# A change to a kernel

A Trainium2 kernel in raw Bass. Each change is traced through the code before it is run; then its result is given, and at the end why.

## The inputs

From the reference program:

~~~python
kernel_name = 'mk_metaformer_d1_conv_nhwc256_r4_6ef7ac'
~~~

The reference program's inputs, by name, type and shape:

~~~text
x: float32 [4, 48, 48, 64]
L0_conv_W_qkv: float32 [64, 192]
L0_conv_b_qkv: float32 [192]
L0_conv_W_proj: float32 [64, 64]
L0_conv_b_proj: float32 [64]
L0_ffn_router_w: float32 [8, 64]
L0_ffn_w1: float32 [8, 682, 64]
L0_ffn_w2: float32 [8, 64, 682]
L0_ffn_w3: float32 [8, 682, 64]
~~~

## The kernel

This version passes the check below. Parts that the changes do not touch are left out, as marked.

~~~python
from contextlib import ExitStack
import numpy as np
import concourse.bass as bass
from concourse import mybir
F32 = mybir.dt.float32
BF16 = mybir.dt.bfloat16
U32 = mybir.dt.uint32
U16 = mybir.dt.uint16
I32 = mybir.dt.int32
ALU = mybir.AluOpType
ACT = mybir.ActivationFunctionType
AX = mybir.AxisListType.X
P = 128
BATCH, SIDE, C = 4, 48, 64
HEADS, HD = 8, 8
WIN, DIL, SHIFT = 8, 2, 4
N = WIN * WIN
TOKENS = BATCH * SIDE * SIDE
TILES = TOKENS // P
PER_IMAGE = SIDE * SIDE // N
G = 4
GROUPS = TILES // G
QKV = 3 * C
E, H = 8, 682
FULL = H // P
REST = H - FULL * P
CHUNKS = FULL + 1
assert CHUNKS == 6
WCOLS = CHUNKS * P
RING = 4
HELD = 3
SLOTS = 384
SUB = SLOTS // P
REGION = TOKENS + SLOTS
MAX_TILES = 2 * TOKENS // SLOTS + E
ROW = C + 2
# ... lines 37 to 42 left out
LAG_SCORE, LAG_MAX, LAG_PT, LAG_PV, LAG_PROJ = 4, 4, 5, 5, 8
GT = G * P
FILL_GROUPS = 5
DRAIN_GROUPS = 4
LAST_UNMASKED = FILL_GROUPS + E - 1
assert (LAST_UNMASKED + 1) * G == MASK_TILE + LAG_SCORE
FIRST_TILES = 5 * G
K_IDENT, K_ROPE, K_SUM, K_PARITY, K_VMASK, K_IOTA, K_BASE = 0, 128, 256, 384, 386, 388, 396
# ... lines 51 to 55 left out
def build(nc, x_win, x_res, w_qkv, w_proj, router, w13, w2, kf, kb, tok_id, pad_rows, out):
    ctx = ExitStack()
    with ctx:
        def sb(name, shape, dt=F32):
            return ctx.enter_context(nc.sbuf_tensor(name, shape, dt))
        def sem(name):
            return ctx.enter_context(nc.semaphore(name))
        rows_dram = nc.dram_tensor("expert_rows", (E * REGION, ROW), U32, kind="Internal").ap()
        x_all = sb("x_all", [P, TILES, C])
        res_all = sb("res_all", [P, TILES, C])
        wqkv_sb = sb("wqkv_sb", [P, W_COLS])
        wproj_sb = sb("wproj_sb", [C + 1, C])
# ... lines 68 to 73 left out
        ident = consts[:, K_IDENT:K_IDENT + P]
        rope_q = consts[:, K_ROPE:K_ROPE + N]
        rope_k = consts[:, K_ROPE + N:K_ROPE + 2 * N]
        sum_twins = consts[:, K_SUM:K_SUM + P]
        parity = consts[:, K_PARITY:K_PARITY + 2]
        v_mask = consts[:, K_VMASK:K_VMASK + 2]
# ... lines 80 to 86 left out
        ln1_mean = sb("ln1_mean", [P, G])
        ln1_c = sb("ln1_c", [P, G, C])
        ln1_sq = sb("ln1_sq", [P, G, C])
# ... lines 90 to 92 left out
        xn = sb("xn", [P, G, 2, C])
        xt = sb("xt", [P, GT])
# ... lines 95 to 101 stand in the diff
        rden = sb("rden", [P, G, HEADS])
        att = sb("att", [P, G, C])
        att_t = sb("att_t", [C + 1, GT])
        ln2_sum = sb("ln2_sum", [P, G])
        ln2_mean = sb("ln2_mean", [P, G])
        ln2_c = sb("ln2_c", [P, G, C])
        ln2_sq = sb("ln2_sq", [P, G, C])
        ln2_var = sb("ln2_var", [P, G])
        ln2_vare = sb("ln2_vare", [P, G])
# ... lines 111 to 118 stand in the diff
        top_if = sb("top_if", [P, G, 2])
        top_d = sb("top_d", [P, G, E])
        top_e = sb("top_e", [P, G, E])
# ... lines 122 to 128 left out
        counted = sb("counted", [P, E], BF16)
        group_sum = sb("group_sum", [P, E])
# ... lines 131 to 137 stand in the diff
        til_s = sb("til_s", [P, E], I32)
        til_f = sb("til_f", [P, E])
# ... lines 140 to 155 left out
        y_out = sb("y_out", [P, SUB, C])
        banks = ctx.enter_context(nc.psum_tensor("bank", [P, 8, 512], F32))
# ... lines 158 to 165 stand in the diff
        ps_k = ps_v = ps[6]
        ps_xt = ps_q = ps_sum = ps[7]
        ps_ot = ps[7][0:C, :]
        ps_cnt = ps[1][:, 0:E]
        ps_h = [ps[2 * r][:, 0:SLOTS] for r in range(RING)]
        ps_g = [ps[2 * r + 1][:, 0:SLOTS] for r in range(RING)]
# ... lines 172 to 178 stand in the diff
        s_dummy = sem("dummy_rows_stored")
        w_in, wr_in, we_in = sem("w_qkv_in"), sem("w_proj_and_router_in"), sem("expert_weights_in")
        init_s = sem("init_done")
        s_bias, s_biased = sem("v_bias_projected"), sem("proj_bias_done")
        s1sum, s1mean, s1c, s1sq, s1var, s1vare, s1rstd, s1xn = [sem("ln1_" + n) for n in ("sum", "mean", "c", "sq", "var", "vare", "rstd", "xn")]
        s_xt, s_xtc = sem("xt_ps"), sem("xt_sb")
        s_qk, s_qst, s_kst = sem("q_and_k_ps"), sem("q_rope_done"), sem("k_rope_done")
        s_sum, s_kbd, s_rows0 = sem("k_sum_ps"), sem("k_bd_done"), sem("first_score_rows_ps")
        s_v, s_vbd = sem("v_ps"), sem("v_bd_done")
        s_score, s_max, s_sub, s_exp = sem("score_ps"), sem("max_done"), sem("sub_done"), sem("exp_done")
        s_pt, s_ptc = sem("pt_ps"), sem("pt_sb")
        s_pv, s_rden, s_att = sem("pv_ps"), sem("rden_done"), sem("att_done")
        s_ot, s_otc = sem("ot_ps"), sem("ot_sb")
        s_proj, s_t = sem("proj_ps"), sem("t_done")
# ... lines 193 to 205 stand in the diff
        s_h, s_silu, s_hid = sem("h_and_g_ps"), sem("silu_done"), sem("hid_done")
        s_yc, s_yodd, s_ytsb, s_yt = sem("y_ps"), sem("y_odd_half_sb"), sem("y_sum_sb"), sem("yt_ps")
        s_yout = [sem(f"y_out_{c}") for c in range(SUB)]
        s_added = [sem(f"y_added_{c}") for c in range(SUB)]
        s_kept = sem("meta_kept")
        out_v = out[0:TOKENS, :].rearrange("(t p) c -> p t c", p=P)
        block = ctx.enter_context(nc.Block())
        def groups(eng, body):
# ... lines 214 to 226 stand in the diff
            return bass.ds(nc.s_assert_within(tg, 0, TILES - G, skip_runtime_bounds_check_because="the loops step through whole groups"), G)
        def after(eng, s, t, back, scale=1):
            v = (t - back + 1) * scale if scale != 1 else t - back + 1
            if not isinstance(v, int):
# ... lines 231 to 236 stand in the diff
        def _(sp):
            sp.dma_start(x_all[:, 0:FIRST_TILES, :], x_win[:, 0:FIRST_TILES, :]).then_inc(x_in, 16)
            sp.dma_start(consts[:], kf).then_inc(c_in, 16)
            sp.dma_start(wqkv_sb[:], w_qkv).then_inc(w_in, 16)
            for dst, src in ((constb[:].bitcast(U16), kb), (tok_sb[:], tok_id), (pad_sb[:], pad_rows)):
                sp.dma_start(dst, src).then_inc(cb_in, 16)
            for dst, src in ((wproj_sb[:], w_proj), (router_sb[:], router)):
                sp.dma_start(dst, src).then_inc(wr_in, 16)
            sp.dma_start(res_all[:, 0:FIRST_TILES, :], x_res[:, 0:FIRST_TILES, :]).then_inc(res_in, 16)
            sp.dma_start(x_all[:, FIRST_TILES:, :], x_win[:, FIRST_TILES:, :]).then_inc(rest_in, 16)
            sp.dma_start(res_all[:, FIRST_TILES:, :], x_res[:, FIRST_TILES:, :]).then_inc(rest_in, 16)
            sp.dma_start(w2_sb[:], w2).then_inc(we_in, 16)
# ... lines 249 to 255 stand in the diff
                    sp.dma_start(out_v[:, tiles_of(tg), :], res_all[:, tiles_of(tg), :]).then_inc(s_tout, 16)
            groups(sp, body)
            sp.wait_ge(s_tile, 2)
            for e in range(E):
                at = sp.value_load(padrow_i[0:1, e:e + 1], min_val=e * REGION, max_val=e * REGION + TOKENS)
# ... lines 261 to 267 stand in the diff
                with sp.Fori(start, end) as n:
                    row0 = nc.s_assert_within((n - start) * SLOTS + e * REGION, e * REGION, e * REGION + TOKENS,
                                              skip_runtime_bounds_check_because="an expert's tiles hold at most all tokens")
                    sp.wait_ge(s_x2, n + 1)
                    sp.wait_ge(s_kept, n + 1)
                    tile_rows = rows_dram[bass.ds(row0, SLOTS), :].rearrange("(c p) r -> p c r", p=P)
                    sp.dma_start(xin[:, :, 0:C], tile_rows[:, :, 0:C]).then_inc(s_xin, 16)
                    sp.dma_start(xin[:, :, C:C + ROW], tile_rows).then_inc(s_xin, 16)
# ... lines 276 to 285 left out
        def _(pe):
# ... lines 287 to 289 left out
            def scores(tg, pair_no, masked):
                after(pe, s_qst, tg, -(G - 1))
                after(pe, s_kbd, tg, -(G - 1))
                after(pe, s_sub, tg + 2 * pair_no + 1, G)
# ... lines 294 to 302 stand in the diff
                        pe.matmul(ps[2 * pair_no + x], ident_b, mask_b.unsqueeze(1).to_broadcast([P, HEADS, N]), start=True, stop=False)
                head_rows(pair_no, 0, not masked).then_inc(s_rows0, 2)
# ... lines 305 to 314 left out
            def scores_rest(tg, pair_no, masked):
                after(pe, s_rows0, tg + 2 * pair_no, -1)
                hold(pe)
                head_rows(pair_no, 1, not masked).then_inc(s_score, 2)
            def turn_probs(t, jt, spare=0):
                after(pe, s_ptc, t, 1)
                hold(pe)
                for _ in range(spare):
                    pe.matmul(ps_pt, ident_b, mask_b.unsqueeze(1).to_broadcast([P, HEADS, N]), start=True, stop=True)
                after(pe, s_exp, t, 0)
                hold(pe)
# ... lines 326 to 332 stand in the diff
                    after(pe, s_att, t - G, -(G - 1))
                hold(pe)
                for pr in range(4):
# ... lines 336 to 344 stand in the diff
                    pe.matmul(ps_bias, wqkv_sb[0:C, W_VBIAS:W_VBIAS + 1], wproj_sb[0:C, :], start=True, stop=True).then_inc(s_bias, 1)
                early = isinstance(b, int) and b < LAG_PROJ
                if isinstance(b, int) and b == LAG_PROJ:
# ... lines 348 to 354 left out
                if ok(b):
                    after(pe, s1xn, b, -(G - 1))
                    after(pe, s_kbd, b - G, -(G - 1))
                    hold(pe)
# ... lines 359 to 384 stand in the diff
                    after(pe, s_kbd, b - G, -(G - 1))
                    hold(pe)
                    for g in range(G):
# ... lines 388 to 400 stand in the diff
                    hold(pe)
# ... lines 402 to 423 stand in the diff
                    after(pe, s_kst, b, -(G - 1))
                    after(pe, s_qst, b, -(G - 1))
                    hold(pe)
                    pe.matmul(ps_sum, sum_twins, k_st[:], start=True, stop=True).then_inc(s_sum, G)
                    for w in range(2 * G):
                        for half in range(2):
                            own = slice(half * C, (half + 1) * C)
# ... lines 431 to 437 stand in the diff
            pe.matmul(ps_cnt, ones_b, counted[:], start=True, stop=True).then_inc(s_cnt, 1)
            def turn_rows(n):
# ... lines 440 to 445 left out
            def hidden(n, e, c):
                q = n * CHUNKS + c
                if c == 0:
# ... lines 449 to 457 stand in the diff
                if c < FULL:
                    pe.matmul(ps_h[c % RING], w13_sb[0:C, e, c, :], xs[0:C, :], start=True, stop=True)
                    pe.matmul(ps_g[c % RING], w13_sb[C:2 * C, e, c, :], xs[C:2 * C, :], start=True, stop=True).then_inc(s_h, 1)
                else:
                    half = SLOTS // 2
                    pe.matmul(ps_h[c % RING][:, 0:half], w13_sb[0:C, e, c, :], xs[0:C, 0:half], start=True, stop=True)
                    pe.matmul(ps_g[c % RING][:, 0:half], w13_sb[C:2 * C, e, c, :], xs[C:2 * C, half:], start=True, stop=True).then_inc(s_h, 1)
# ... lines 465 to 472 left out
            def turn_y(k, hid_free):
                pe.wait_ge(s_ytsb, k + 1)
                pe.wait_ge(s_hid, hid_free)
                hold(pe)
                for c in range(SUB):
                    mm = pe.transpose(ps_yt[c], y_t[:, c * P:(c + 1) * P], ident[0:C, 0:C])
                mm.then_inc(s_yt, 1)
# ... lines 480 to 482 left out
            for e in range(E):
                end = pe.value_load(ends_i[0:1, e:e + 1], min_val=e + 1, max_val=MAX_TILES)
# ... lines 485 to 493 stand in the diff
            turn_y(start, start * CHUNKS + HELD)
        @block.scalar
        def _(act):
            act.wait_ge(c_in, 16)
            act.wait_ge(init_s, 2)
            def normalize1(tg):
# ... lines 500 to 502 left out
                for g in range(G):
                    mm = act.activation(xn[:, g, :, :], ln1_c[:, g, :].unsqueeze(1).to_broadcast([P, 2, C]), ACT.Copy, scale=ln1_rstd[:, g:g + 1])
                mm.then_inc(s1xn, G)
            def normalize2(tg):
# ... lines 507 to 513 stand in the diff
            def keep_turned(t, jt):
                after(act, s_pt, t, 0)
                after(act, s_pv, t, 2)
                act.activation(pt[:, jt % 2, :, :], ps_pt[:, :], ACT.Copy).then_inc(s_ptc, 1)
            def exponent(t, jt):
# ... lines 519 to 564 stand in the diff
                    after(act, s_log, route, -(G - 1))
                    after(act, s_idx, route, 1)
# ... lines 567 to 589 stand in the diff
                act.wait_ge(s_x2, n + 2)
                act.activation(xs[:], ps_x, ACT.Copy).then_inc(s_xs, 1)
# ... lines 592 to 611 left out
        def _(dve):
# ... lines 613 to 617 left out
            def ln1_total(tg):
                after(dve, s1mean, tg, 1)
                dve.reduce_sum(ln1_sum[:], x_all[:, tiles_of(tg), :], AX).then_inc(s1sum, G)
            def ln1_average(tg):
# ... lines 622 to 627 stand in the diff
            def ln1_variance(tg):
                after(dve, s1var, tg, -(G - 1))
                after(dve, s1rstd, tg, 1)
                dve.tensor_scalar(ln1_vare[:], ln1_var[:], 1.0 / C, EPS_C, ALU.mult, ALU.add).then_inc(s1vare, G)
            def ln2_total(tg):
                after(dve, s_t, tg, -(G - 1))
                dve.reduce_sum(ln2_sum[:], res_all[:, tiles_of(tg), :], AX).then_inc(s2sum, G)
            def ln2_average(tg):
# ... lines 636 to 641 stand in the diff
            def ln2_variance(tg):
                after(dve, s2var, tg, -(G - 1))
                after(dve, s2rstd, tg, 1)
                dve.tensor_scalar(ln2_vare[:], ln2_var[:], 1.0 / C, EPS_T, ALU.mult, ALU.add).then_inc(s2vare, G)
# ... lines 646 to 701 left out
            def soften(t, jt):
                after(dve, s_score, t, 0)
                unit, k = jt // 2 * 2, jt % 2 * 2 * P
                sc = banks[:, unit:unit + 2, k:k + 2 * P].rearrange("p x (h k) -> p x h k", k=N)
                top_s = smax[:, jt % 2, :].rearrange("p (x h) -> p x h", x=2)
                dve.reduce_max(top_s, sc, AX).then_inc(s_max, 1)
                after(dve, s_max, t, 0)
                after(dve, s_pt, t, 2)
                dve.tensor_tensor(probs[:, jt % 2, :, :].rearrange("p (x h) k -> p x h k", x=2), sc,
                                  top_s.unsqueeze(3).to_broadcast([P, 2, HEADS // 2, N]), ALU.subtract).then_inc(s_sub, 1)
            def rotate(tg, src, dst, which, table, s_done, s_read, last_read):
                after(dve, s_qk, tg, -(G - 1))
                after(dve, s_read, last_read, -(G - 1))
                dve.scalar_tensor_tensor(out=dst[:].rearrange("p (w n) -> p w n", n=N), in0=src.rearrange("p (w n) -> p w n", n=N),
                                         scalar=wqkv_sb[:, W_BIAS + which:W_BIAS + which + 1],
                                         in1=table.unsqueeze(1).to_broadcast([P, 2 * G, N]), op0=ALU.add, op1=ALU.mult).then_inc(s_done, G)
            dve.wait_ge(x_in, 16)
            ln1_total(0)
# ... lines 720 to 733 stand in the diff
                if isinstance(b, int) and b == LAG_PROJ:
                    dve.wait_ge(res_in, 16)
# ... lines 736 to 798 stand in the diff
            dve.wait_ge(s_cnt, 1)
            dve.tensor_copy(cnt_f[:], ps_cnt).then_inc(s_tstep, 1)
            dve.wait_ge(s_tstep, 1)
            dve.tensor_scalar(til_f[:], cnt_f[:], float(SLOTS - 1), None, ALU.add).then_inc(s_tstep, 1)
            dve.tensor_tensor(padrow_f[:], cnt_f[:], region_base, ALU.add).then_inc(s_tstep, 1)
# ... lines 804 to 855 left out
            for e in range(E):
                end = dve.value_load(ends_i[0:1, e:e + 1], min_val=e + 1, max_val=MAX_TILES)
                with dve.Fori(start, end) as n:
                    for c in range(CHUNKS):
# ... lines 860 to 866 left out
                        mm.then_inc(s_hid, 1)
# ... lines 868 to 873 left out
        def _(pool):
# ... lines 875 to 931 stand in the diff
                    pool.wait_ge(s_yout[c], k + 1)
                    if isinstance(k, int):
                        after(pool, s_added[c], k, 1, 16)
                    hold(pool)
                    pool.indirect_dma_start(out, bass.IndirectOffsetOnAxis(ap=token[:, c:c + 1], axis=0),
                                            y_out[:, c, :], None, compute_op=ALU.add).then_inc(s_added[c], 16)
            pool.wait_ge(s_tout, 16 * GROUPS)
# ... lines 939 to 941 left out
            pool.wait_ge(s_tile, 2)
# ... lines 943 to 948 stand in the diff
def window_order():
    n_side = SIDE // (WIN * DIL)
    wins, masked = [], []
# ... lines 952 to 997 left out
def kernel(x, L0_conv_W_qkv, L0_conv_b_qkv, L0_conv_W_proj, L0_conv_b_proj, L0_ffn_router_w, L0_ffn_w1, L0_ffn_w2, L0_ffn_w3):
# ... lines 999 to 1005 left out
    for which, w in enumerate((w1, w3)):
# ... lines 1007 to 1019 left out
    for which in range(2):
# ... lines 1021 to 1037 left out
    rows = np.asarray(r.results[0]["out"])
# ... lines 1039 to 1041 left out
~~~

## The check

Each version is built for the chip and then run in the instruction-level simulator with its race detector on. The run must end, and the outputs must be finite and agree with the reference within bounds. A version can fail by a data race, a semaphore race, a deadlock, NaN or inf, wrong values, a read of memory that it has not written, or a refusal by the build. The simulator fills memory that was never written with NaN and refuses most reads of bytes that still belong to an earlier tile.

## Change 1, to the kernel above

~~~diff
--- before.py
+++ after.py
@@ -95,7 +95,7 @@
         q_st = sb("q_st", [P, GT])
         k_st = sb("k_st", [P, GT])
         k_bd = sb("k_bd", [P, 2, GT])
-        v_bd = sb("v_bd", [P, G, 2, 4, 18])
+        v_bd = sb("v_bd", [P, 2, G, 2, 4, 18])
         smax = sb("smax", [P, 2, HEADS])
         probs = sb("probs", [P, 2, HEADS, N])
         pt = sb("pt", [P, 2, 4, P])
@@ -111,8 +111,7 @@
         ln2_rstd = sb("ln2_rstd", [P, G])
         xn2 = sb("xn2", [P, G, C])
         xn2_t = sb("xn2_t", [P, 2, P])
-        xkeep = sb("xkeep", [P, G, C])
-        rows = sb("rows", [P, G, 2, ROW], U32)
+        rows = sb("rows", [P, 2, G, 2, ROW], U32)
         logits = sb("logits", [P, G, E])
         top = sb("top", [P, G, E])
         top_i = sb("top_i", [P, G, E], U32)
@@ -131,7 +130,7 @@
         place = sb("place", [P, G, E])
         place2 = sb("place2", [P, G, 2, E])
         slot_f = sb("slot_f", [P, G, 2])
-        slot_u = sb("slot_u", [P, G, 2], U32)
+        slot_u = sb("slot_u", [P, 2, G, 2], U32)
         cnt_f = sb("cnt_f", [P, E])
         cnt_i = sb("cnt_i", [P, E], I32)
         til_i = sb("til_i", [P, E], I32)
@@ -158,8 +157,8 @@
         ps = [banks[:, i, :] for i in range(8)]
         ps_proj = ps[0][:, 0:G * C]
         ps_log = ps[1][:, 0:G * E]
-        ps_xn2t = ps[2][:, 0:2 * P]
-        ps_pos = ps[3][:, 0:G * E]
+        ps_xn2t = ps[6][:, 0:2 * P]
+        ps_pos = ps[6][:, 2 * P:2 * P + G * E]
         ps_bias = ps[3][C:C + 1, 0:C]
         ps_pt = ps[4]
         ps_pv = ps[5][:, 0:G * 72]
@@ -172,7 +171,7 @@
         rest = banks[:, 2 * (FULL % RING):2 * (FULL % RING) + 2, 0:SLOTS // 2]
         ps_x = ps_h[2]
         ps_y = ps_h[3]
-        ps_yt = [ps[7][:, c * C:(c + 1) * C] for c in range(SUB)]
+        ps_yt = [ps_g[2][:, c * C:(c + 1) * C] for c in range(SUB)]
         c_in, cb_in = sem("float_consts_in"), sem("other_consts_in")
         x_in, res_in, rest_in = sem("first_x_in"), sem("first_residual_in"), sem("rest_in")
         s_half = sem("minus_half_set")
@@ -193,13 +192,12 @@
         s_tout = sem("t_stored")
         s2sum, s2mean, s2c, s2sq, s2var, s2vare, s2rstd, s2xn = [sem("ln2_" + n) for n in ("sum", "mean", "c", "sq", "var", "vare", "rstd", "xn")]
         s_x2t, s_x2tc, s_log, s_logc = sem("xn2t_ps"), sem("xn2t_sb"), sem("logits_ps"), sem("logits_sb")
-        s_keep = sem("xn2_kept")
         s_max8, s_idx, s_idxf, s_topd, s_tope = sem("max8"), sem("idx8"), sem("idx_f"), sem("top_d"), sem("top_e")
         s_z, s_gden, s_grec, s_gates = sem("z_two"), sem("gate_den"), sem("gate_rec"), sem("gates_done")
         s_chosen, s_members, s_gsum, s_counted, s_tstep = sem("chosen_done"), sem("members_done"), sem("group_sum"), sem("counted_done"), sem("tile_count_step")
         s_pos, s_place, s_place2, s_slotf, s_slotu = sem("pos_ps"), sem("place"), sem("place2"), sem("slot_f"), sem("slot_u")
         s_rows, s_meta = sem("rows_done"), sem("rows_meta")
-        s_scat = sem("rows_scattered")
+        s_scat = [sem("rows_scattered_" + n) for n in ("even", "odd")]
         s_pad = sem("pads_stored")
         s_cnt, s_tile = sem("count_ps"), sem("tile_counts")
         s_xin, s_x2, s_xs = sem("xin_in"), sem("x_ps"), sem("xs_sb")
@@ -214,13 +212,14 @@
             def ok(t):
                 return not isinstance(t, int) or 0 <= t < TILES
             for g in range(FILL_GROUPS):
-                body(g * G, ok, False)
-            with eng.Fori(FILL_GROUPS * G, (LAST_UNMASKED + 1) * G, G) as b:
-                body(b, ok, False)
-            with eng.Fori((LAST_UNMASKED + 1) * G, TILES - G, G) as b:
-                body(b, ok, True)
+                body(g * G, ok, False, g % 2)
+            for lo, hi, masked in ((FILL_GROUPS, LAST_UNMASKED + 1, False), (LAST_UNMASKED + 1, GROUPS - 1, True)):
+                assert (hi - lo) % 2 == 0
+                with eng.Fori(lo * G, hi * G, 2 * G) as b:
+                    body(b, ok, masked, lo % 2)
+                    body(b + G, ok, masked, (lo + 1) % 2)
             for g in range(GROUPS - 1, GROUPS + DRAIN_GROUPS):
-                body(g * G, ok, True)
+                body(g * G, ok, True, g % 2)
         def tiles_of(tg):
             if isinstance(tg, int):
                 return bass.ds(tg, G)
@@ -231,6 +230,10 @@
                 eng.wait_ge(s, v)
             elif v > 0:
                 eng.wait_ge(s, min(v, TILES * scale))
+        def landed(eng, tg, k):
+            v = (tg - k * G) * 16 + 2 * G * 16
+            if not isinstance(v, int) or v > 0:
+                eng.wait_ge(s_scat[k], v)
         def hold(eng):
             eng.nop(nofuse=True)
         @block.sync
@@ -249,7 +252,7 @@
             sp.dma_start(w13_sb[:], w13).then_inc(we_in, 16)
             sp.wait_ge(x_in, 16)
             sp.dma_start(out[TOKENS:TOKENS + SLOTS, :].rearrange("(c p) d -> p c d", p=P), x_all[:, 0:SUB, :]).then_inc(s_dummy, 16)
-            def body(b, ok, masked):
+            def body(b, ok, masked, par):
                 tg = b - 2 * G
                 if ok(tg):
                     after(sp, s_t, tg, -(G - 1))
@@ -261,7 +264,8 @@
                 sp.dma_start(rows_dram[bass.ds(at, SLOTS), :].rearrange("(c p) r -> p c r", p=P),
                              pad_sb[:]).then_inc(s_pad, 16)
             sp.wait_ge(s_pad, 16 * E)
-            sp.wait_ge(s_scat, 16 * 2 * TILES)
+            for k in range(2):
+                sp.wait_ge(s_scat[k], 16 * TILES)
             start = 0
             for e in range(E):
                 end = sp.value_load(ends_i[0:1, e:e + 1], min_val=e + 1, max_val=MAX_TILES)
@@ -294,9 +298,6 @@
                 if pair_no == 0:
                     after(pe, s_t, tg - 2 * G, -(G - 1))
                     after(pe, s_logc, tg - 3 * G, -(G - 1))
-                else:
-                    after(pe, s_x2tc, tg - 2 * G, -(G - 1))
-                    after(pe, s_place, tg - 3 * G, -(G - 1))
                 hold(pe)
                 if masked:
                     for x in range(2):
@@ -326,7 +327,7 @@
                 for pr in range(4):
                     mm = pe.transpose(ps_pt[:, pr * P:(pr + 1) * P], probs[:, jt % 2, 2 * pr:2 * pr + 2, :], ident)
                 mm.then_inc(s_pt, 1)
-            def weigh_values(t, jt):
+            def weigh_values(t, jt, vpar):
                 after(pe, s_ptc, t, 0)
                 after(pe, s_vbd, t - jt, -(G - 1))
                 if jt == 0:
@@ -336,9 +337,9 @@
                     for w in range(2):
                         mm = pe.matmul(ps_pv[w * N:(w + 1) * N, jt * 72 + pr * 18:jt * 72 + (pr + 1) * 18],
                                        pt[:, jt % 2, pr % 2 * 2 + pr // 2, w * N:(w + 1) * N],
-                                       v_bd[:, jt, w, pr, :], start=True, stop=True)
+                                       v_bd[:, vpar, jt, w, pr, :], start=True, stop=True)
                 mm.then_inc(s_pv, 1)
-            def body(b, ok, masked):
+            def body(b, ok, masked, par):
                 att_g, out_g, route, send = b - G, b - 2 * G, b - 3 * G, b - 4 * G
                 if isinstance(b, int) and b == G:
                     pe.wait_ge(wr_in, 32)
@@ -359,26 +360,23 @@
                     for g in range(G):
                         mm = pe.transpose(ps_xt[:, g * P:(g + 1) * P], xn[:, g, :, :], ident)
                     mm.then_inc(s_xt, G)
+                if ok(b - LAG_PV):
+                    weigh_values(b - LAG_PV, 3, par)
+                if ok(att_g):
+                    if isinstance(b, int) and b == G:
+                        pe.wait_ge(s_biased, 1)
+                    scores(att_g, 1, masked)
+                    turn_probs(att_g, 0, 0 if early else 2)
+                    scores_rest(att_g, 1, masked)
                 if ok(send):
                     after(pe, s_members, send, -(G - 1))
                     pe.wait_ge(s_counted, send + G)
-                    after(pe, s_sub, b - LAG_PT, 0)
+                    after(pe, s_vbd, att_g, -(G - 1))
                     hold(pe)
                     pe.matmul(ps_pos, tri_b, members[:], start=True, stop=False)
                     for g in range(1, G):
                         pe.matmul(ps_pos[:, g * E:G * E], ones_b, members[:, 0:G - g, :], start=False, stop=False)
                     pe.matmul(ps_pos, ones_b, counted[:].unsqueeze(1).to_broadcast([P, G, E]), start=False, stop=True).then_inc(s_pos, G)
-                if ok(b - LAG_PV):
-                    weigh_values(b - LAG_PV, 3)
-                if ok(att_g):
-                    turn_probs(att_g, 0, 0 if early else 6)
-                if ok(route):
-                    after(pe, s2xn, route, -(G - 1))
-                    after(pe, s_sub, b - LAG_PT, 0)
-                    hold(pe)
-                    for m in range(2):
-                        mm = pe.transpose(ps_xn2t[:, m * P:(m + 1) * P], xn2[:, 2 * m:2 * m + 2, :], ident)
-                    mm.then_inc(s_x2t, G)
                 if ok(out_g):
                     after(pe, s_att, out_g, -(G - 1))
                     after(pe, s_xtc, b, -(G - 1))
@@ -388,13 +386,24 @@
                         mm = pe.transpose(ps_ot[:, g * P:(g + 1) * P], att[:, g, :], ident)
                     mm.then_inc(s_ot, G)
                 if ok(att_g):
-                    weigh_values(att_g, 0)
-                if ok(att_g):
-                    if isinstance(b, int) and b == G:
-                        pe.wait_ge(s_biased, 1)
-                    scores(att_g, 1, masked)
+                    weigh_values(att_g, 0, 1 - par)
+                if ok(route):
+                    after(pe, s2xn, route, -(G - 1))
+                    after(pe, s_vbd, att_g, -(G - 1))
+                    after(pe, s_place, send, -(G - 1))
+                    hold(pe)
+                    for m in range(2):
+                        mm = pe.transpose(ps_xn2t[:, m * P:(m + 1) * P], xn2[:, 2 * m:2 * m + 2, :], ident)
+                    mm.then_inc(s_x2t, G)
+                if ok(att_g):
                     turn_probs(att_g + 1, 1)
-                    scores_rest(att_g, 1, masked)
+                if ok(out_g):
+                    after(pe, s_otc, out_g, -(G - 1))
+                    after(pe, s_sub, att_g + 1, 0)
+                    hold(pe)
+                    for g in range(G):
+                        mm = pe.matmul(ps_proj[:, g * C:(g + 1) * C], att_t[:, g * P:(g + 1) * P], wproj_sb[:], start=True, stop=True)
+                    mm.then_inc(s_proj, G)
                 if ok(route):
                     after(pe, s_x2tc, route, -(G - 1))
                     after(pe, s_sub, att_g + 1, 0)
@@ -402,22 +411,17 @@
                     for m in range(2):
                         mm = pe.matmul(ps_log[:, m * 2 * E:(m + 1) * 2 * E], xn2_t[:, m, :], router_sb[:], start=True, stop=True)
                     mm.then_inc(s_log, G)
-                if ok(out_g):
-                    after(pe, s_otc, out_g, -(G - 1))
-                    after(pe, s_sub, att_g + 1, 0)
-                    hold(pe)
-                    for g in range(G):
-                        mm = pe.matmul(ps_proj[:, g * C:(g + 1) * C], att_t[:, g * P:(g + 1) * P], wproj_sb[:], start=True, stop=True)
-                    mm.then_inc(s_proj, G)
                 if ok(b):
                     after(pe, s_xtc, b, -(G - 1))
                     after(pe, s_otc, out_g, -(G - 1))
                     after(pe, s_vbd, b - G, -(G - 1))
+                    after(pe, s_x2tc, route, -(G - 1))
+                    after(pe, s_place, send, -(G - 1))
                     hold(pe)
                     pe.matmul(ps_q, wqkv_sb[0:C, W_QK:W_QK + P], xt[0:C, :], start=True, stop=True)
                     pe.matmul(ps_k, wqkv_sb[C:2 * C, W_QK:W_QK + P], xt[C:2 * C, :], start=True, stop=True).then_inc(s_qk, G)
                 if ok(att_g):
-                    weigh_values(att_g + 1, 1)
+                    weigh_values(att_g + 1, 1, 1 - par)
                 if ok(att_g):
                     turn_probs(att_g + 2, 2)
                 if ok(b):
@@ -431,7 +435,7 @@
                             mm = pe.matmul(ps_v[own, w * C:(w + 1) * C], xt[own, w * N:(w + 1) * N], wqkv_sb[own, W_V:W_V + C], start=True, stop=True)
                     mm.then_inc(s_v, G)
                 if ok(att_g):
-                    weigh_values(att_g + 2, 2)
+                    weigh_values(att_g + 2, 2, 1 - par)
             groups(pe, body)
             pe.wait_ge(s_counted, TILES + G)
             after(pe, s_place, TILES - 1, 0)
@@ -449,9 +453,10 @@
                     pe.wait_ge(s_xs, n + 1)
                 if c < 2:
                     pe.wait_ge(s_hid, q + HELD - 1)
+                if c == 2:
+                    pe.wait_ge(s_yout[SUB - 1], n + 1)
                 if c == 3:
                     pe.wait_ge(s_ytsb, n + 1)
-                    pe.wait_ge(s_yout[SUB - 1], n + 1)
                 if c >= RING:
                     pe.wait_ge(s_hid, q + HELD - RING + 1)
                 hold(pe)
@@ -485,9 +490,8 @@
                 with pe.Fori(start, end) as n:
                     for c in range(CHUNKS):
                         hidden(n, e, c)
-                    pe.wait_ge(s_hid, n * CHUNKS + (HELD + 3))
+                    turn_y(n, n * CHUNKS + (HELD + 3))
                     turn_rows(n + 1)
-                    turn_y(n, n * CHUNKS + (HELD + RING))
                     for pair_no in range(CHUNKS // 2):
                         down(n, e, pair_no)
                 start = end
@@ -507,7 +511,7 @@
                 after(act, s2rstd, tg, -(G - 1))
                 after(act, s2c, tg, -(G - 1))
                 after(act, s_x2t, tg, 1)
-                after(act, s_keep, tg, 1)
+                after(act, s_rows, tg, 1)
                 for g in range(G):
                     mm = act.activation(xn2[:, g, :], ln2_c[:, g, :], ACT.Copy, scale=ln2_rstd[:, g:g + 1])
                 mm.then_inc(s2xn, G)
@@ -519,46 +523,36 @@
                 after(act, s_sub, t, 0)
                 act.activation(probs[:, jt % 2, :, :], probs[:, jt % 2, :, :], ACT.Exp).then_inc(s_exp, 1)
             normalize1(0)
-            def body(b, ok, masked):
+            def body(b, ok, masked, par):
                 att_g, out_g, route, send = b - G, b - 2 * G, b - 3 * G, b - 4 * G
+                if ok(att_g):
+                    after(act, s_v, att_g, -(G - 1))
+                    after(act, s_pv, att_g - 2 * G, -(G - 1))
+                    v = ps_v.rearrange("p (x d) -> p x d", d=2 * HD)
+                    for h in range(2):
+                        mm = act.activation(v_bd[:, 1 - par, :, :, :, h * HD:(h + 1) * HD].rearrange("p g w a d -> p (g w a) d"),
+                                            v[:, :, h * HD:(h + 1) * HD], ACT.Copy, scale=v_mask[:, h:h + 1])
+                    mm.then_inc(s_vbd, G)
                 if ok(b - LAG_PT):
                     keep_turned(b - LAG_PT, 3)
                 if ok(b):
                     after(act, s_xt, b, -(G - 1))
                     after(act, s_v, b - G, -(G - 1))
                     act.activation(xt[:], ps_xt, ACT.Copy).then_inc(s_xtc, G)
+                if ok(att_g):
+                    exponent(att_g, 0)
+                    keep_turned(att_g, 0)
                 if ok(route):
                     normalize2(route)
                 if ok(att_g):
-                    exponent(att_g, 0)
-                if ok(send):
-                    after(act, s_keep, send, -(G - 1))
-                    after(act, s_scat, send, 1, 32)
-                    for k in range(2):
-                        mm = act.activation(rows[:, :, k, 0:C].bitcast(F32), xkeep[:], ACT.Copy)
-                    mm.then_inc(s_rows, G)
-                if ok(att_g):
-                    after(act, s_v, att_g, -(G - 1))
-                    after(act, s_pv, att_g - G, -(G - 1))
-                    v = ps_v.rearrange("p (x d) -> p x d", d=2 * HD)
-                    for h in range(2):
-                        mm = act.activation(v_bd[:, :, :, :, h * HD:(h + 1) * HD].rearrange("p g w a d -> p (g w a) d"),
-                                            v[:, :, h * HD:(h + 1) * HD], ACT.Copy, scale=v_mask[:, h:h + 1])
-                    mm.then_inc(s_vbd, G)
-                    keep_turned(att_g, 0)
-                if ok(route):
-                    after(act, s_x2t, route, -(G - 1))
-                    act.activation(xn2_t[:].rearrange("p a d -> p (a d)"), ps_xn2t, ACT.Copy).then_inc(s_x2tc, G)
+                    exponent(att_g + 1, 1)
                 if ok(out_g):
                     after(act, s_ot, out_g, -(G - 1))
                     after(act, s_proj, out_g, 1)
                     act.activation(att_t[0:C, :], ps_ot, ACT.Copy).then_inc(s_otc, G)
                 if ok(route):
-                    after(act, s2xn, route, -(G - 1))
-                    after(act, s_rows, route, 1)
-                    act.activation(xkeep[:], xn2[:], ACT.Copy).then_inc(s_keep, G)
-                if ok(att_g):
-                    exponent(att_g + 1, 1)
+                    after(act, s_x2t, route, -(G - 1))
+                    act.activation(xn2_t[:].rearrange("p a d -> p (a d)"), ps_xn2t, ACT.Copy).then_inc(s_x2tc, G)
                 if ok(att_g):
                     keep_turned(att_g + 1, 1)
                 if ok(route):
@@ -567,23 +561,27 @@
                     act.activation(logits[:].rearrange("p a d -> p (a d)"), ps_log, ACT.Copy).then_inc(s_logc, G)
                 if ok(att_g):
                     exponent(att_g + 2, 2)
-                if ok(att_g):
                     keep_turned(att_g + 2, 2)
-                if ok(route):
-                    after(act, s_topd, route, -(G - 1))
-                    after(act, s_z, route, 1)
-                    after(act, s_gates, route, 1)
-                    act.activation(top_e[:], top_d[:], ACT.Exp).then_inc(s_tope, G)
                 if ok(b):
                     after(act, s_sum, b, -(G - 1))
                     after(act, s_score, b - G, -(G - 1))
                     for k in range(2):
                         mm = act.activation(k_bd[:, k, :], ps_sum, ACT.Copy, scale=parity[:, k:k + 1])
                     mm.then_inc(s_kbd, G)
+                if ok(att_g):
+                    exponent(att_g + 3, 3)
                 if ok(b + G):
                     normalize1(b + G)
-                if ok(att_g):
-                    exponent(att_g + 3, 3)
+                if ok(route):
+                    after(act, s2xn, route, -(G - 1))
+                    landed(act, route - 2 * G, 1 - par)
+                    for k in range(2):
+                        mm = act.activation(rows[:, 1 - par, :, k, 0:C].bitcast(F32), xn2[:], ACT.Copy)
+                    mm.then_inc(s_rows, G)
+                    after(act, s_topd, route, -(G - 1))
+                    after(act, s_z, route, 1)
+                    after(act, s_gates, route, 1)
+                    act.activation(top_e[:], top_d[:], ACT.Exp).then_inc(s_tope, G)
             groups(act, body)
             act.activation(gate_h[:, 0, 0:E], ident[:, 0:E], ACT.Silu)
             def copy_rows(n):
@@ -622,6 +620,10 @@
                 after(dve, s1sum, tg, -(G - 1))
                 after(dve, s1c, tg, 1)
                 dve.tensor_scalar(ln1_mean[:], ln1_sum[:], 1.0 / C, None, ALU.mult).then_inc(s1mean, G)
+            def ln1_center_squares(tg):
+                after(dve, s1c, tg, -(G - 1))
+                after(dve, s1var, tg, 1)
+                dve.tensor_tensor(ln1_sq[:], ln1_c[:], ln1_c[:], ALU.mult).then_inc(s1sq, G)
             def ln1_squares(tg):
                 after(dve, s1sq, tg, -(G - 1))
                 dve.reduce_sum(ln1_var[:], ln1_sq[:], AX).then_inc(s1var, G)
@@ -636,6 +638,14 @@
                 after(dve, s2sum, tg, -(G - 1))
                 after(dve, s2c, tg, 1)
                 dve.tensor_scalar(ln2_mean[:], ln2_sum[:], 1.0 / C, None, ALU.mult).then_inc(s2mean, G)
+            def ln2_center(tg):
+                after(dve, s2mean, tg, -(G - 1))
+                after(dve, s2xn, tg, 1)
+                dve.tensor_tensor(ln2_c[:], res_all[:, tiles_of(tg), :], ln2_mean[:].unsqueeze(2).to_broadcast([P, G, C]), ALU.subtract).then_inc(s2c, G)
+            def ln2_center_squares(tg):
+                after(dve, s2c, tg, -(G - 1))
+                after(dve, s2var, tg, 1)
+                dve.tensor_tensor(ln2_sq[:], ln2_c[:], ln2_c[:], ALU.mult).then_inc(s2sq, G)
             def ln2_squares(tg):
                 after(dve, s2sq, tg, -(G - 1))
                 dve.reduce_sum(ln2_var[:], ln2_sq[:], AX).then_inc(s2var, G)
@@ -720,14 +730,16 @@
             ln1_average(0)
             dve.wait_ge(c_in, 16)
             dve.wait_ge(w_in, 16)
-            for w in range(2):
-                for g in range(G):
-                    mm = dve.tensor_copy(v_bd[:, g, w, :, 16:18], v_mask.unsqueeze(1).to_broadcast([P, 4, 2]))
+            for k in range(2):
+                for w in range(2):
+                    for g in range(G):
+                        mm = dve.tensor_copy(v_bd[:, k, g, w, :, 16:18], v_mask.unsqueeze(1).to_broadcast([P, 4, 2]))
             mm.then_inc(init_s, 1)
+            ln1_center_squares(0)
             ln1_squares(0)
             ln1_variance(0)
             dve.wait_ge(init_s, 2)
-            def body(b, ok, masked):
+            def body(b, ok, masked, par):
                 new, att_g, out_g, route, send = b + G, b - G, b - 2 * G, b - 3 * G, b - 4 * G
                 if isinstance(b, int) and b == FIRST_TILES - 2 * G:
                     dve.wait_ge(rest_in, 32)
@@ -736,63 +748,72 @@
                 if isinstance(b, int) and b == G:
                     dve.wait_ge(s_bias, 1)
                     dve.tensor_tensor(wproj_sb[C:C + 1, :], ps_bias, wproj_sb[C:C + 1, :], ALU.add).then_inc(s_biased, 1)
+                if ok(att_g):
+                    soften(att_g, 0)
                 if ok(new):
                     ln1_total(new)
-                if ok(route):
-                    ln2_squares(route)
+                if ok(out_g):
+                    after(dve, s_pv, out_g, -(G - 1))
+                    o = ps_pv.rearrange("p (x d) -> p x d", d=18)
+                    dve.reciprocal(rden[:].rearrange("p g (a h) -> p (g a) h", h=2), o[:, :, 16:18]).then_inc(s_rden, G)
                 if ok(new):
                     ln1_average(new)
-                if ok(route):
-                    ln2_variance(route)
-                if ok(att_g):
-                    soften(att_g, 0)
+                if ok(out_g):
+                    after(dve, s_rden, out_g, -(G - 1))
+                    after(dve, s_ot, out_g, 1)
+                    dve.tensor_tensor(att[:].rearrange("p g (a h d) -> p (g a) h d", h=2, d=HD),
+                                      o[:, :, 0:16].rearrange("p x (h d) -> p x h d", d=HD),
+                                      rden[:].rearrange("p g (a h) -> p (g a) h", h=2).unsqueeze(3).to_broadcast([P, 4 * G, 2, HD]),
+                                      ALU.mult).then_inc(s_att, G)
+                if ok(att_g):
+                    soften(att_g + 1, 1)
                 if ok(send):
                     place_rows(send)
                     gate_sums(send)
                     keep_chosen(send)
                     gate_divisor(send)
                     slots(send)
-                if ok(out_g):
-                    after(dve, s_pv, out_g, -(G - 1))
-                    o = ps_pv.rearrange("p (x d) -> p x d", d=18)
-                    dve.reciprocal(rden[:].rearrange("p g (a h) -> p (g a) h", h=2), o[:, :, 16:18]).then_inc(s_rden, G)
-                if ok(send):
                     gate_reciprocal(send)
-                if ok(out_g):
-                    after(dve, s_rden, out_g, -(G - 1))
-                    after(dve, s_ot, out_g, 1)
-                    dve.tensor_tensor(att[:].rearrange("p g (a h d) -> p (g a) h d", h=2, d=HD),
-                                      o[:, :, 0:16].rearrange("p x (h d) -> p x h d", d=HD),
-                                      rden[:].rearrange("p g (a h) -> p (g a) h", h=2).unsqueeze(3).to_broadcast([P, 4 * G, 2, HD]),
-                                      ALU.mult).then_inc(s_att, G)
+                if ok(new):
+                    ln1_center_squares(new)
                 if ok(send):
                     gate_values(send)
                 if ok(att_g):
-                    soften(att_g + 1, 1)
+                    soften(att_g + 2, 2)
                 if ok(new):
                     ln1_squares(new)
+                if ok(out_g):
+                    after(dve, s_proj, out_g, -(G - 1))
+                    dve.tensor_tensor(res_all[:, tiles_of(out_g), :], ps_proj.rearrange("p (g c) -> p g c", c=C), res_all[:, tiles_of(out_g), :], ALU.add).then_inc(s_t, G)
+                if ok(new):
                     ln1_variance(new)
-                if ok(att_g):
-                    soften(att_g + 2, 2)
+                if ok(b):
+                    rotate(b, ps_k, k_st, 1, rope_k, s_kst, s_sum, b - G)
+                if ok(out_g):
+                    ln2_total(out_g)
                 if ok(b):
                     rotate(b, ps_q, q_st, 0, rope_q, s_qst, s_score, b - G)
-                    rotate(b, ps_k, k_st, 1, rope_k, s_kst, s_sum, b - G)
-                if ok(out_g):
-                    after(dve, s_proj, out_g, -(G - 1))
-                    dve.tensor_tensor(res_all[:, tiles_of(out_g), :], ps_proj.rearrange("p (g c) -> p g c", c=C), res_all[:, tiles_of(out_g), :], ALU.add).then_inc(s_t, G)
+                if ok(out_g):
+                    ln2_average(out_g)
                 if ok(route):
                     pick(route)
-                if ok(out_g):
-                    ln2_total(out_g)
+                if ok(att_g):
+                    soften(att_g + 3, 3)
+                if ok(out_g):
+                    ln2_center(out_g)
                 if ok(route):
                     pick_numbers(route)
                 if ok(out_g):
-                    ln2_average(out_g)
-                if ok(att_g):
-                    soften(att_g + 3, 3)
+                    ln2_center_squares(out_g)
                 if ok(route):
                     as_float(route)
+                if ok(out_g):
+                    ln2_squares(out_g)
+                if ok(route):
                     mark_chosen(route)
+                if ok(out_g):
+                    ln2_variance(out_g)
+                if ok(route):
                     mark_members(route)
                     sum_members(route)
             groups(dve, body)
@@ -875,57 +896,53 @@
             pool.memset(minus_half[:], -0.5).then_inc(s_half, 1)
             pool.wait_ge(x_in, 16)
             pool.wait_ge(s_half, 1)
-            def center(x, mean, c, sq, s_mean, s_c, s_sq, s_var, s_norm, tg):
-                after(pool, s_mean, tg, -(G - 1))
-                after(pool, s_norm, tg, 1)
-                pool.tensor_tensor(c[:], x, mean[:].unsqueeze(2).to_broadcast([P, G, C]), ALU.subtract).then_inc(s_c, G)
-                after(pool, s_c, tg, -(G - 1))
-                after(pool, s_var, tg, 1)
-                pool.tensor_tensor(sq[:], c[:], c[:], ALU.mult).then_inc(s_sq, G)
+            def center(tg):
+                after(pool, s1mean, tg, -(G - 1))
+                after(pool, s1xn, tg, 1)
+                pool.tensor_tensor(ln1_c[:], x_all[:, tiles_of(tg), :], ln1_mean[:].unsqueeze(2).to_broadcast([P, G, C]), ALU.subtract).then_inc(s1c, G)
             def root(rstd, vare, s_vare, s_rstd, s_norm, tg):
                 after(pool, s_vare, tg, -(G - 1))
                 after(pool, s_norm, tg, 1)
                 pool.tensor_tensor(rstd[:], vare[:], minus_half[:], ALU.pow).then_inc(s_rstd, G)
-            def scatter(tg, picks):
+            def scatter(spar, picks):
                 for i in picks:
-                    pool.indirect_dma_start(rows_dram, bass.IndirectOffsetOnAxis(ap=slot_u[:, i // 2, i % 2:i % 2 + 1], axis=0),
-                                            rows[:, i // 2, i % 2, :], None).then_inc(s_scat, 16)
-            def fill_meta(tg):
-                after(pool, s_scat, tg, 1, 32)
+                    pool.indirect_dma_start(rows_dram, bass.IndirectOffsetOnAxis(ap=slot_u[:, spar, i // 2, i % 2:i % 2 + 1], axis=0),
+                                            rows[:, spar, i // 2, i % 2, :], None).then_inc(s_scat[spar], 16)
+            def fill_meta(tg, spar):
+                landed(pool, tg - 2 * G, spar)
                 after(pool, s_gates, tg, -(G - 1))
                 after(pool, s_slotf, tg, -(G - 1))
                 hold(pool)
-                m = rows[:, :, :, C:ROW]
+                m = rows[:, spar, :, :, C:ROW]
                 pool.tensor_copy(m.bitcast(F32)[:, :, :, 0], gates[:])
                 pool.tensor_copy(m[:, :, :, 1], tok_sb[:, tiles_of(tg)].unsqueeze(2).to_broadcast([P, G, 2])).then_inc(s_meta, G)
-                pool.tensor_copy(slot_u[:], slot_f[:]).then_inc(s_slotu, G)
+                pool.tensor_copy(slot_u[:, spar, :, :], slot_f[:]).then_inc(s_slotu, G)
                 after(pool, s_slotu, tg, -(G - 1))
                 after(pool, s_meta, tg, -(G - 1))
                 after(pool, s_rows, tg, -(G - 1))
                 hold(pool)
-            center(x_all[:, 0:G, :], ln1_mean, ln1_c, ln1_sq, s1mean, s1c, s1sq, s1var, s1xn, 0)
+            center(0)
             root(ln1_rstd, ln1_vare, s1vare, s1rstd, s1xn, 0)
-            def body(b, ok, masked):
+            def body(b, ok, masked, par):
                 if isinstance(b, int) and b == FIRST_TILES - 2 * G:
                     pool.wait_ge(rest_in, 32)
                 if isinstance(b, int) and b == 4 * G:
                     pool.wait_ge(cb_in, 48)
                 new, out_g, route, send = b + G, b - 2 * G, b - 3 * G, b - 4 * G
-                if ok(route):
+                drain = isinstance(b, int) and b >= TILES
+                if ok(route) and not (drain and b > TILES):
                     root(ln2_rstd, ln2_vare, s2vare, s2rstd, s2xn, route)
                 if ok(new):
-                    center(x_all[:, tiles_of(new), :], ln1_mean, ln1_c, ln1_sq, s1mean, s1c, s1sq, s1var, s1xn, new)
+                    center(new)
                 if ok(send):
-                    fill_meta(send)
-                    scatter(send, (0, 1, 2))
+                    fill_meta(send, par)
+                    scatter(par, (0, 1, 2, 3))
                 if ok(new):
                     root(ln1_rstd, ln1_vare, s1vare, s1rstd, s1xn, new)
+                if ok(out_g) and drain:
+                    root(ln2_rstd, ln2_vare, s2vare, s2rstd, s2xn, out_g)
                 if ok(send):
-                    scatter(send, (3, 4))
-                if ok(out_g):
-                    center(res_all[:, tiles_of(out_g), :], ln2_mean, ln2_c, ln2_sq, s2mean, s2c, s2sq, s2var, s2xn, out_g)
-                if ok(send):
-                    scatter(send, (5, 6, 7))
+                    scatter(par, (4, 5, 6, 7))
             groups(pool, body)
             def add_rows(k):
                 for c in range(SUB):
@@ -943,6 +960,9 @@
             start = 0
             for e in range(E):
                 end = pool.value_load(ends_i[0:1, e:e + 1], min_val=e + 1, max_val=MAX_TILES)
+                for c in range(SUB):
+                    pool.wait_ge(s_added[c], start * 16 + 32)
+                hold(pool)
                 with pool.Fori(start, end) as n:
                     add_rows(n + 2)
                 start = end
~~~

### Trace

**1. Hunks in order.**
- `v_bd`, `rows` and `slot_u` gain a parity dimension. `xkeep` and `s_keep` go.
- `ps_xn2t` and `ps_pos` move from banks 2 and 3 to bank 6, columns 0:256 and 256:288. `ps_yt` moves from bank 7 to `ps_g[2]`, bank 5.
- `s_scat` becomes two semaphores. `groups` runs two bodies per trip and passes `par`. `landed` is new.
- SP waits on both scatter semaphores.
- PE: pair 1 of `scores` loses two waits, and the body is reordered.
- PE experts: the `s_yout` wait moves to c == 2, and `turn_y` goes before `turn_rows`.
- Act: `v_bd` is filled first, and `rows` is copied from `xn2` at the end.
- DVE: takes over the ln1 squares and the ln2 centring and squares, and is reordered.
- Pool: loses that work, moves some roots in the drain, scatters by parity, and waits on `s_added` before each expert.

**2. Loop cover.** TILES = 72 and GROUPS = 18. Fill covers g = 0..4, the loops cover 5..12 (8 groups) and 13..16 (4 groups), and the tail covers 17..21. Both asserts hold. `lo % 2` is 1 for both loops and the trip advances two groups, so `par` = g % 2 everywhere. In the last trip b = 60, the second body is at 64, and `new` = 68 = TILES - G, which is inside `tiles_of`.

**3. Parity of `v_bd`.** At body g, Act writes group g-1 into `1 - par`, which is its parity. `weigh_values(b - LAG_PV, 3, par)` is tile 4g-5, in group g-2, parity `par`; jt 0..2 use group g-1 with `1 - par`. Could Act overwrite values still in use? It waits for `s_pv` of `att_g - 2 * G`, group g-3, the last holder of that half, and its last weighing was in PE body g-1. Columns 16:18 are preset for both k.

**4. `landed` arithmetic.** A group posts 8 × 16 = 128 on its parity's semaphore. Up to group j of parity k the total is 64(j-k)+128, and `(tg - k * G) * 16 + 128` with tg = 4j gives the same.
- Pool at g = 5: send = 4, tg = -4, k = 1, so v = 0.
- Act at g = 5: route = 8, tg = 0, k = 0, so v = 128.
- The end gives 9 × 128 = 1152 = `16 * TILES`.

Can later increments fill an earlier count? The DMA page of the Trainium skill warns that two DMAs in flight on one semaphore can meet a partial wait. Group g-3 is scattered only after Act's `s_rows`, which follows `landed` for g-5, and Pool itself waits for `landed` of g-6 before scattering g-4. Each wait asks for everything issued on that parity, so the counts are exact.

**5. `rows`, `slot_u`, `xn2`.** Act writes the data columns of half `1 - par` for g-3 after g-5 has landed. Pool writes the metadata and `slot_u[par]` for g-4 after g-6 has landed, and waits on `s_slotu`, `s_meta` and `s_rows` before scattering. `xn2` is rewritten in `normalize2` only after `s_x2t` and `s_rows` of the previous group, which are its two readers.

**6. Bank 6.** Within one body the users are v of g-1, pos, xn2t, k, v. Pos waits for `s_vbd` of att_g, so v has been read. The transposes wait for `s_vbd` and `s_place`. K waits for `s_vbd`, `s_x2tc` and `s_place`. V waits for `s_kst`. The PSUM page of the Trainium skill says a `start` clears the whole bank's bits, but pos closes its three-step group before the transposes are issued, and no other accumulation is open there. `place_rows` is left out; the old pair 1 wait used `s_place` as the release of the pos bank. Pair 1 now shares banks 2 and 3 with nothing except `ps_bias`, and at b == G `s_biased` still precedes `scores(att_g, 1, masked)`.

**7. Banks 0, 1, 7.** Proj and logits wait for `s_sub` of att_g + 1, so jt 0 and 1 are softened. Pair 0 of the next body waits for `s_t` and `s_logc`. Bank 7 runs xt, ot, q, sum, separated by `s_xtc`, `s_otc`, then `s_qst`, with `s_kbd` before the next xt.

**8. Is there a cycle in a middle body, say g = 8?**
- DVE soften 0 needs pair 0. The reciprocal needs PE's weigh 3, early in the body. Soften 1 needs `s_pt` of the preceding jt 3.
- Act: `v_bd`, keep 3, xt, exponent 0, keep 0 (PE turn 0 precedes pos), `normalize2` (Pool's first root, fed by DVE body 7), exponent 1.
- PE pos needs only old members and `s_vbd`. DVE `place_rows` follows soften 1, so `s_place` comes. xn2t follows, then turn 1 with exponent 1 already issued; `att_t` and `xn2_t` follow.
- `ln1_center_squares` needs Pool `center(new)`, which stands before `fill_meta` and needs only `ln1_average`, issued earlier. `fill_meta` then gets `gate_values`.
- Soften 2 needs scores 1 and turn 0. Rotate needs q and k, which need `s_x2tc` and `s_otc`. `pick` needs `s_logc`, ahead of exponent 2 on Act.
- `normalize1` needs Pool's ln1 root, which needs `ln1_variance`, ahead of the rotates.

No arrow points back.

**9. LN hazards on DVE.** `ln2_center` waits for `s2mean` and `s2xn` of the previous group. `ln2_center_squares` waits for `s2c` and `s2var`, and `ln2_squares` for `s2sq`. `ln2_total` rewrites `ln2_sum`, whose reader's `s2mean` DVE has already waited on. For ln1, Pool's rewrite of `ln1_c` waits for `s1xn`, which follows the old squares through var, vare and rstd. All operands are SBUF tiles with equal start partitions.

**10. Drain roots.** At g = 18 the root of route 15 runs (b = TILES is not above TILES), then that of out_g 16. At g = 19 route 16 is skipped and out_g 17 is done. At g = 20 route 17 is skipped. Each runs once. The root of 16 in body 18 waits for DVE's `ln2_variance(16)`, which needs `s2xn` of 15, fed by the first root. Nothing that DVE's `ln2_variance(16)` waits for needs scatters 4..7 of body 18.

**11. Expert phase.** `s_hid` carries an offset of 3, since c ≥ RING waits for `q + HELD - RING + 1`. The wait `n * CHUNKS + 6` therefore means chunks 0..2 are done, so bank 5 (g of chunk 2) and bank 4 (`ps_x`) are both free, and `turn_rows` inherits the wait. Chunk 2 of the next tile waits for `s_yout[SUB - 1] >= n + 1` before rewriting bank 5. Could that wait hang one chunk earlier than before? It asks for the evacuation of `turn_y(n - 1)`, issued in tile n-1. The evacuating lines are left out, so their place against chunk 2 is not visible; the printed lines show no cycle.

**12. `s_added`.** Before expert e, k = 0..start+1 have been issued, so 16(start + 2) = `start * 16 + 32`. For e = 0 that needs two earlier calls to `add_rows`; they fall in left-out lines, and `n + 2` implies them.

**13. Space.** Growth is 2304 + 2112 + 32 - 1024 = 3424 bytes per partition; the total cannot be formed.

**14. Weighing.** No fault was found in the printed lines. The riskiest new access is xn2t beside pos in bank 6, closed by `after(pe, s_place, send, -(G - 1))`. Remaining doubt sits in the unseen y evacuation and the space total. The forecast is a pass.

Verdict before the run: it passes the check (chance of passing: 82 in 100).

### Result

The version passed the check. It also gave the right result on a Trainium2 chip.

## Why change 1 passed

A near version failed with a semaphore race:

~~~text
SemaphoreRace: Activation (I-3573) waits for semaphore $178 rows_scattered >= 128, which can be met by Pool (I-6718) (incremented it to 16), Pool (I-6721) (incremented it to 32), Pool (I-6724) (incremented it to 48), Pool (I-6727) (incremented it to 64), Pool (I-6733) (incremented it to 80), Pool (I-6736) (incremented it to 96), Pool (I-6739) (incremented it to 112), Pool (I-6742) (incremented it to 128) and also by Pool (I-6791) (incremented it to 144), Pool (I-6794) (incremented it to 160), Pool (I-6797) (incremented it to 176), Pool (I-6800) (incremented it to 192), Pool (I-6806) (incremented it to 208), Pool (I-6809) (incremented it to 224), Pool (I-6812) (incremented it to 240), Pool (I [cut]
~~~

From that version to this one:

~~~diff
--- before.py
+++ after.py
@@ -198,5 +198,5 @@
         s_pos, s_place, s_place2, s_slotf, s_slotu = sem("pos_ps"), sem("place"), sem("place2"), sem("slot_f"), sem("slot_u")
         s_rows, s_meta = sem("rows_done"), sem("rows_meta")
-        s_scat = sem("rows_scattered")
+        s_scat = [sem("rows_scattered_" + n) for n in ("even", "odd")]
         s_pad = sem("pads_stored")
         s_cnt, s_tile = sem("count_ps"), sem("tile_counts")
@@ -231,4 +231,8 @@
             elif v > 0:
                 eng.wait_ge(s, min(v, TILES * scale))
+        def landed(eng, tg, k):
+            v = (tg - k * G) * 16 + 2 * G * 16
+            if not isinstance(v, int) or v > 0:
+                eng.wait_ge(s_scat[k], v)
         def hold(eng):
             eng.nop(nofuse=True)
@@ -261,5 +265,6 @@
                              pad_sb[:]).then_inc(s_pad, 16)
             sp.wait_ge(s_pad, 16 * E)
-            sp.wait_ge(s_scat, 16 * 2 * TILES)
+            for k in range(2):
+                sp.wait_ge(s_scat[k], 16 * TILES)
             start = 0
             for e in range(E):
@@ -570,5 +575,5 @@
                 if ok(route):
                     after(act, s2xn, route, -(G - 1))
-                    after(act, s_scat, route - G, 1, 32)
+                    landed(act, route - 2 * G, 1 - par)
                     for k in range(2):
                         mm = act.activation(rows[:, 1 - par, :, k, 0:C].bitcast(F32), xn2[:], ACT.Copy)
@@ -903,7 +908,7 @@
                 for i in picks:
                     pool.indirect_dma_start(rows_dram, bass.IndirectOffsetOnAxis(ap=slot_u[:, spar, i // 2, i % 2:i % 2 + 1], axis=0),
-                                            rows[:, spar, i // 2, i % 2, :], None).then_inc(s_scat, 16)
+                                            rows[:, spar, i // 2, i % 2, :], None).then_inc(s_scat[spar], 16)
             def fill_meta(tg, spar):
-                after(pool, s_scat, tg - G, 1, 32)
+                landed(pool, tg - 2 * G, spar)
                 after(pool, s_gates, tg, -(G - 1))
                 after(pool, s_slotf, tg, -(G - 1))
~~~

The risky spot is the scatter count once `rows` and `slot_u` are double-buffered. In the near version Act waits with `after(act, s_scat, route - G, 1, 32)`. At route = 8 that is 4 × 32 = 128, meant for group 0's eight DMAs.

Group 1 uses the other half. Its `s_rows` is issued a body earlier, so Pool may already be scattering it on the same semaphore. The message shows this: `>= 128` can be met by the increments up to 128 and also by 144, 160 and onward.

Here `scatter` increments `s_scat[spar]`, and `landed` waits for (tg − kG)·16 + 128, which is everything issued on that parity. The next DMAs on that parity need `s_rows`, which Act increments only after its `landed`; `fill_meta` holds its own `landed` before them as well.

In the starting kernel one semaphore was safe: `rows` had a single half, and Act waited `after(act, s_scat, send, 1, 32)`, for all earlier scatters, before the `s_rows` that releases new ones.

The rule is in the DMA skill page (one semaphore per in-flight slot, not one per stream) and in the message.

The trace in hindsight. Step 4 decided it: its values 0, 128 and 1152 recount correctly, and it ties later increments to `s_rows`. Step 14 ranked bank 6 as riskiest, but the near version broke at the scatter count.

Step 6 is false in "shares banks 2 and 3 with nothing except `ps_bias`": `ps_h[1]`, `ps_g[1]` and `rest` lie there too, in the expert phase. Step 8 is false in "needs only old members and `s_vbd`": pos also has `pe.wait_ge(s_counted, send + G)`. It is false too in "needs only `ln1_average`": `center` also has `after(pool, s1xn, tg, 1)`, which `normalize1` of the group before meets.

Steps 6, 8, 11 and 12 leaned on left-out lines (`place_rows`, `pick`, the y evacuation, the first `add_rows` calls). The pass settles for this build the space total and the absence of a hang there.

To carry over. When a buffer filled or drained by DMAs is split into two halves, check that halves whose DMAs can be in flight together have a completion semaphore each, unless every wait takes the total of both, and that every increment which a wait does not count is ordered after that wait or after the increments that it counts.
